# A change to a kernel

A Trainium2 kernel in raw Bass. Each change is traced through the code before it is run; then its result is given, and at the end why.

## The inputs

From the reference program:

~~~python
kernel_name = 'mk_perceiver_d1_seqx_r2_46bd22'
~~~

The reference program's inputs, by name, type and shape:

~~~text
x: float32 [16, 64, 2048]
ctx_4096: float32 [16, 1601, 2048]
L0_xattn_conv_w: float32 [1, 2, 7]
L0_xattn_bn_gamma: float32 [1]
L0_xattn_bn_beta: float32 [1]
L0_attn_wq: float32 [2048, 2048]
L0_attn_wk: float32 [2048, 512]
L0_attn_wv: float32 [2048, 512]
L0_attn_wo: float32 [2048, 2048]
L0_ffn_gate_w: float32 [8, 2048]
L0_ffn_base_w: float32 [2048, 2048]
L0_ffn_base_b: float32 [2048]
L0_ffn_lora_A: float32 [8, 16, 2048]
L0_ffn_lora_B: float32 [8, 2048, 16]
~~~

## The kernel

This version passes the check below. Parts that the changes do not touch are left out, as marked.

~~~python
import numpy as np
import concourse.bass as bass
import concourse.mybir as mybir
F32 = mybir.dt.float32
F32R = mybir.dt.float32r
BF16 = mybir.dt.bfloat16
ALU = mybir.AluOpType
ACT = mybir.ActivationFunctionType
AX = mybir.AxisListType
B, C, L, CM = 16, 64, 2048, 1601
K = 38
NT = 16
# ... lines 13 to 20 stand in the diff
    for p in range(128):
        if p >= 1:
            c[p - 1, C_SHL + p] = 1.0
        if p <= 126:
# ... lines 25 to 32 stand in the diff
    c[:, C_COS:C_COS + 64] = np.cos(ang)[:, d // 2].T
    c[:, C_SIN:C_SIN + 64] = np.where(d % 2 == 0, -1.0, 1.0)[:, None] * np.sin(ang)[:, d // 2].T
    e = np.arange(8)
    c[:, C_TRI:C_TRI + 64] = (e[None, :] < e[:, None]).astype(np.float32).reshape(1, 64)
# ... lines 37 to 42 stand in the diff
        self.q = {n: [] for n in ("vector", "scalar", "gpsimd", "tensor", "sync")}
        self.sem = {n: nc.alloc_semaphore("s_" + n) for n in ("vector", "scalar", "gpsimd", "tensor")}
        self.count = {n: 0 for n in self.sem}
        self.dcount = {}
    def op(self, eng, fn, waits):
        self.count[eng] += 1
        self.q[eng].append((waits, fn, self.sem[eng], 1))
        return (self.sem[eng], self.count[eng])
    def V(self, fn, *w):
        return self.op("vector", fn, w)
    def A(self, fn, *w):
        return self.op("scalar", fn, w)
    def P(self, fn, *w):
        return self.op("gpsimd", fn, w)
    def T(self, fn, *w):
        return self.op("tensor", fn, w)
    def D(self, eng, sem, out, in_, *w):
# ... lines 60 to 65 stand in the diff
            for t in waits:
# ... lines 67 to 75 stand in the diff
    x2d = nc.dram_tensor("x2d", [128, 2, NT, HT], F32).ap()
    base = (nc.sbuf_base + 63) // 64 * 64
    names = [0]
    def at(off, shape, dt=F32):
        names[0] += 1
        return nc.alloc_sbuf_tensor_at(f"t{names[0]}", [128] + shape, dt, offset=base + off)
    KB = 1024
    top = [128 * KB]
    def sb(shape, dt=F32):
        n = 1
        for s in shape:
            n *= s
        n *= 2 if dt == BF16 else 4
        off = top[0]
        top[0] += (n + 31) // 32 * 32
        return at(off, shape, dt)
    def sem(n):
        return nc.alloc_semaphore(n)
    XN = at(0, [2, NT, HT])
    ATH = at(0, [NT, HT], F32R)
    ATL = at(32 * KB, [NT, HT], F32R)
    AF0 = at(0, [NT, HT])
    AF1 = at(32 * KB, [NT, HT])
    XF0 = at(64 * KB, [NT, HT])
    XF1 = at(96 * KB, [NT, HT])
# ... lines 101 to 120 stand in the diff
    SB = [sb([HT]) for _ in range(2)]
    PTs = [sb([HT]) for _ in range(2)]
    qr_off = top[0]
    qr = [sb([HT]) for _ in range(2)]
# ... lines 125 to 161 stand in the diff
    d_r = [sem(f"d_r{i}") for i in range(NR)]
    d_w = [sem(f"d_w{i}") for i in range(3)]
    d_xr = [sem("d_xr0"), sem("d_xr1")]
    d_s = sem("d_s"); d_s2 = sem("d_s2"); d_rc = [sem("d_rc0"), sem("d_rc1")]
    d_o = [sem("d_o0"), sem("d_o1")]
    d_ln = sem("d_ln")
    ones = cst[:, C_ONES:C_ONES + 128]
    ident = cst[:, C_ID:C_ID + 128]
    k_c = Q.D("sync", d_c, cst[:, :], cst_d)
    k_c = Q.D("sync", d_c, w16[:, 0:14], cw)
# ... lines 172 to 177 stand in the diff
    def bc(ap, n):
        return ap.rearrange("p (a n) -> p a n", a=1).to_broadcast([128, n, HT])
    def layernorm(x, scratch, bank, waits, bank_free):
        k = V(lambda e: e.tensor_reduce(R1[:, :], over_t(x[:, :, :]), AX.X, ALU.add), *waits)
        k = T(lambda e: e.matmul(bank[:, :], ones, R1[:, :], start=True, stop=True), k, bank_free, k_c)
        k = V(lambda e: e.tensor_scalar(Mn[:, :], bank[:, :], 1.0 / L, None, ALU.mult), k)
        a = V(lambda e: e.tensor_tensor(x[:, 0:11, :], x[:, 0:11, :], bc(Mn[:, :], 11), ALU.subtract), k)
        b = P(lambda e: e.tensor_tensor(x[:, 11:16, :], x[:, 11:16, :], bc(Mn[:, :], 5), ALU.subtract), k)
        k1 = A(lambda e: e.activation(scratch[:, 0:11, :], x[:, 0:11, :], ACT.Square), a)
        k2 = A(lambda e: e.activation(scratch[:, 11:16, :], x[:, 11:16, :], ACT.Square), b)
        k = V(lambda e: e.tensor_reduce(R1[:, :], over_t(scratch[:, :, :]), AX.X, ALU.add), k1, k2)
        k = T(lambda e: e.matmul(bank[:, :], ones, R1[:, :], start=True, stop=True), k)
        k = V(lambda e: e.tensor_scalar(Mn[:, :], bank[:, :], 1.0 / L, EPS, ALU.mult, ALU.add), k)
        bf = k
# ... lines 192 to 248 stand in the diff
    kl = T(lambda e: e.matmul(PA[1][:, 0:192].rearrange("p (g t) -> p g t", t=3), cst[:, C_SHL:C_SHL + 128],
                              st[:, :, 13:16], start=True, stop=True), k)
    kr = T(lambda e: e.matmul(PA[2][:, 0:192].rearrange("p (g t) -> p g t", t=3), cst[:, C_SHR:C_SHR + 128],
                              st[:, :, 0:3], start=True, stop=True), k)
    kl = V(lambda e: e.tensor_copy(Yp[:, :, 0:3], PA[1][:, 0:192].rearrange("p (g t) -> p g t", t=3)), kl)
    k = V(lambda e: e.tensor_copy(Yp[:, :, 19:22], PA[2][:, 0:192].rearrange("p (g t) -> p g t", t=3)), kr)
    Zf = Z[:, :, :].rearrange("p s (b t) -> p (s b) t", t=NT)
    for ch in range(2):
        for tap in range(7):
            src = Yp[:, ch * 32:ch * 32 + 32, tap:tap + 16]
# ... lines 259 to 263 left out
    def total(src, col):
        k1 = V(lambda e: e.tensor_reduce(sc[:, col + 2:col + 4], src, AX.X, ALU.add), k)
        k2 = T(lambda e: e.matmul(PA[1][:, 0:2], ones, sc[:, col + 2:col + 4], start=True, stop=True), k1)
# ... lines 267 to 275 left out
    for s in range(2):
        k = V(lambda e, s=s: e.tensor_scalar(Z[:, s, :], Z[:, s, :], sc[:, 12 + s:13 + s], w16[:, 14:15],
                                             ALU.mult, ALU.mult), k)
    k = V(lambda e: e.tensor_scalar(Z[:, :, :], Z[:, :, :], w16[:, 15:16], 0.0, ALU.add, ALU.max), k)
    k = A(lambda e: e.activation(Zt[:, :, :], Z[:, :, :], ACT.Exp, scale=-1.0), k)
    k = V(lambda e: e.tensor_scalar(Zt[:, :, :], Zt[:, :, :], 1.0, None, ALU.add), k)
    k = V(lambda e: e.reciprocal(A12[:, :, :], Zt[:, :, :]), k)
    k = V(lambda e: e.tensor_tensor(Dm, A12[:, 0, :].rearrange("p (b t) -> p b t", t=NT),
# ... lines 284 to 315 stand in the diff
        r, s = n % 3, n % NH_
        k = Q.D("sync", d_w[r], raw[r][:, 0:nk, :], src, wst["raw"][r])
        rr, hh, ll = raw[r][:, 0:nk, :], wh[s][:, 0:nk, :], wlo[s][:, 0:nk, :]
        k = A(lambda e: e.activation(hh, rr, ACT.Copy), k, wst["wf"][s])
        k = P(lambda e: e.tensor_tensor(ll, rr, hh.bitcast(F32), ALU.subtract), k, wst["wf"][s])
        wst["raw"][r] = k
        return s, k
    pend = []
    def order(items):
        for it in items:
            pend.append(it)
# ... lines 327 to 333 left out
    def project(X, xk, extra=None):
# ... lines 335 to 343 left out
            def fn(e, c=c, s=s, nk=nk):
                for q in range(nk):
                    kt = 4 * c + q
                    xh, xl = (XHx[:, kt, :], XLx[:, kt, :]) if c < 4 else (extra[0][:, :], extra[1][:, :])
                    e.matmul(bank[:, :], wh[s][:, q, :], xl, start=(c == 0 and q == 0), stop=False)
                    e.matmul(bank[:, :], wlo[s][:, q, :], xh, start=False, stop=False)
                    m = e.matmul(bank[:, :], wh[s][:, q, :], xh, start=False, stop=(c == total_ - 1 and q == nk - 1))
                return m
# ... lines 352 to 354 left out
    def wblock(w, nb, extra=False):
        src = w[nb]
        out_ = [(src[:, 4 * c:4 * c + 4, :], 4) for c in range(4)]
# ... lines 358 to 360 left out
    def lnsplit(x, scratch, hi, lo_, waits):
        i = pan[0] % 3
        pan[0] += 1
        k, bf_ = layernorm(x, scratch, PA[i], waits, pa_free[i])
        pa_free[i] = bf_
        a = V(lambda e: e.tensor_tensor(x[:, 0:11, :], x[:, 0:11, :], bc(Rs[:, :], 11), ALU.mult), k)
        b_ = P(lambda e: e.tensor_tensor(x[:, 11:16, :], x[:, 11:16, :], bc(Rs[:, :], 5), ALU.mult), k)
        a1 = A(lambda e: e.activation(hi[:, 0:8, :], x[:, 0:8, :], ACT.Copy), a)
# ... lines 369 to 375 stand in the diff
        sinb = cst[:, C_SIN:C_SIN + 64].rearrange("p (a n) -> p a n", a=1).to_broadcast([128, 8, 64])
        def v3(ap):
            return ap.rearrange("p (a n) -> p a n", n=64)
        a = V(lambda e: e.stream_shuffle(qs[:, :], bank[:, :], swap), k, rope_free[0])
        b_ = V(lambda e: e.tensor_tensor(v3(t1[:, :]), v3(bank[:, :]), cosb, ALU.mult), k, rope_free[0])
        c = P(lambda e: e.tensor_tensor(v3(qs[:, :]), v3(qs[:, :]), sinb, ALU.mult), a)
        d = P(lambda e: e.tensor_tensor(dst, t1[:, :], qs[:, :], ALU.add), b_, c, dst_free)
        rope_free[0] = d
        return d, b_
# ... lines 385 to 441 stand in the diff
        return b_
    def qkv_attention(X, xk, region_free, at_free):
        for nb in range(4):
            order(wblock(wqkv, 16 + nb))
        for nb in range(4):
            order(wblock(wqkv, 20 + nb))
        for nb in range(16):
            order(wblock(wqkv, nb))
# ... lines 450 to 457 left out
        def vturn(j, kx):
            def fn(e):
                for tb in range(4):
                    m = e.transpose(PT[j % 2][:, tb * 128:tb * 128 + 128], SB[j % 2][:, tb * 128:tb * 128 + 128], ident)
                return m
# ... lines 463 to 470 left out
            kx = V(lambda e, j=j, bank=bank: e.tensor_copy(SB[j % 2][:, :], bank[:, :]), k, st_["SB"][j % 2], region_free)
# ... lines 472 to 476 left out
        last = None
        for i in range(18):
            if i >= 2:
                pt = transpose_p(i - 2, sco.pop(i - 2))
            if i < 16:
# ... lines 482 to 486 left out
                kq, bf_ = rope(qr[i % 2][:, :], bank, k, st_["qr"][i % 2] or region_free)
                pa_free[pi] = bf_
                kqs = kq if i == 0 else kq
            if i >= 2:
                last = times_v(i - 2, pt, kvs[-1], at_free)
            if i >= 1 and i <= 16:
                sco[i - 1] = qk_scores(i - 1, kprev, kks[-1])
# ... lines 494 to 501 stand in the diff
        kst = None
        for nb in range(16):
            s = rcn[0] % 2
            rcn[0] += 1
            kr_ = Q.D("sync", d_rc[s], rc[s][:, :], x1d[:, h, nb, :], rc_free[s], k_sx1)
            i, bank, k = project(X, [xk])
            k = V(lambda e, s=s, bank=bank: e.tensor_tensor(ev[s][:, :], bank[:, :], rc[s][:, :], ALU.add), k, kr_, ev_free[s])
# ... lines 509 to 519 left out
        def fn(e):
            for tb in range(4):
                for kt in range(16):
                    xh = XHx[:, kt, tb * 128:tb * 128 + 128]
                    xl = XLx[:, kt, tb * 128:tb * 128 + 128]
                    o_ = b1[:, tb * 8:tb * 8 + 8]
                    e.matmul(o_, xl, gwh[:, kt, :], start=(kt == 0), stop=False)
                    e.matmul(o_, xh, gwl[:, kt, :], start=False, stop=False)
                    m = e.matmul(o_, xh, gwh[:, kt, :], start=False, stop=(kt == 15))
            return m
# ... lines 530 to 535 left out
        for tb in range(4):
# ... lines 537 to 572 left out
    def ffn_half(h, X, xk, need, x2k):
# ... lines 574 to 576 left out
        for nb in range(16):
            s = rcn[0] % 2
            rcn[0] += 1
            kr_ = Q.D("sync", d_rc[s], rc[s][:, :], x2d[:, h, nb, :], rc_free[s], *x2k)
            i, bank, k = project(X, [xk], (lgh, lgl, kl_))
            k = V(lambda e, s=s, bank=bank, nb=nb: e.scalar_tensor_tensor(
                ev[s][:, :], bank[:, :], bbs[:, nb:nb + 1], rc[s][:, :], ALU.add, ALU.add), k, kr_, ev_free[s])
            pa_free[i] = k
            rc_free[s] = k
# ... lines 586 to 593 stand in the diff
    kat, kxd = qkv_attention(XX, [k], k_x1[1], k_x1[1])
    kl1 = Q.D("sync", d_ln, XF0[:, :, :], x1d[:, 1, :, :], k_sx1, kxd)
    k1 = lnsplit(XF0, XF1[:, :, :], XH_, XL_, [kl1])
    ks2, kwo = wo_half(0, AX2, kat)
    kat2, kxd2 = qkv_attention(XX, [k1], None, kwo)
    kl2 = Q.D("sync", d_ln, XF0[:, :, :], x2d[:, 0, :, :], *ks2, kxd2)
    k2 = lnsplit(XF0, XF1[:, :, :], XH_, XL_, [kl2])
# ... lines 601 to 606 left out
    with nc.Block() as block:
        @block.sync
        def _(e):
# ... lines 610 to 623 left out
def layout(x, ctx_4096, conv_w, gamma, beta, wq, wk, wv, wo, gate_w, base_w, base_b, lora_A, lora_B):
# ... lines 625 to 627 left out
    xt = ac(x.reshape(2, HT, 128, NT).transpose(2, 0, 3, 1))
    ctxT = ac(ctx.transpose(0, 2, 1))
# ... lines 630 to 632 left out
    wqkv = ac(w.reshape(128, NT, 24, 128).transpose(2, 0, 1, 3))
    wo_ = ac(f(wo)[cols, :].reshape(16, 128, 128, NT).transpose(3, 1, 0, 2))
    la = f(lora_A).reshape(128, L).T
    wl = ac(la.reshape(128, NT, 128))
    bw = f(base_w).T.reshape(128, NT, 128, NT).transpose(3, 0, 1, 2)
    lb = f(lora_B).transpose(0, 2, 1).reshape(128, 128, NT).transpose(2, 0, 1)
    wb = ac(np.concatenate([bw, lb[:, :, None, :]], axis=2))
    gw = ac(f(gate_w).T.reshape(128, NT, 8))
# ... lines 641 to 647 stand in the diff
    from concourse.bass_utils import run_bass_kernel_spmd
    arrays = layout(x, ctx_4096, L0_xattn_conv_w, L0_xattn_bn_gamma, L0_xattn_bn_beta, L0_attn_wq, L0_attn_wk,
                    L0_attn_wv, L0_attn_wo, L0_ffn_gate_w, L0_ffn_base_w, L0_ffn_base_b, L0_ffn_lora_A,
# ... lines 651 to 653 left out
    out = nc.dram_tensor("out", [128, 2, NT, HT], F32, kind="ExternalOutput").ap()
# ... lines 655 to 658 left out
~~~

## The check

Each version is built for the chip and then run in the instruction-level simulator with its race detector on. The run must end, and the outputs must be finite and agree with the reference within bounds. A version can fail by a data race, a semaphore race, a deadlock, NaN or inf, wrong values, a read of memory that it has not written, or a refusal by the build. The simulator fills memory that was never written with NaN and refuses most reads of bytes that still belong to an earlier tile.

## Change 1, to the kernel above

~~~diff
--- before.py
+++ after.py
@@ -13,8 +13,11 @@
 HT = 512
 HB = 8
 EPS = 1e-5
+FMAX = 3.4028234663852886e38
+TINY = 1e-20
+U32 = mybir.dt.uint32
 NEG = -1.0e30
-C_ONES, C_SHL, C_SHR, C_ID, C_MASK, C_COS, C_SIN, C_TRI, C_SEL, C_END = 0, 128, 256, 384, 512, 640, 704, 768, 832, 960
+C_ONES, C_SHL, C_SHR, C_ID, C_MASK, C_COS, C_SIN, C_TRI, C_SEL, C_IOTA, C_END = 0, 128, 256, 384, 512, 576, 640, 704, 768, 896, 960
 def constants():
     c = np.zeros((128, C_END), np.float32)
     c[:, C_ONES:C_ONES + 128] = 1.0
@@ -25,8 +28,8 @@
             c[p + 1, C_SHR + p] = 1.0
         c[p, C_ID + p] = 1.0
     q = np.arange(128)
-    ok = (q[:, None] // 64 == q[None, :] // 64) & (q[None, :] <= q[:, None])
-    c[:, C_MASK:C_MASK + 128] = np.where(ok, 0.0, NEG)
+    c[:, C_MASK:C_MASK + 64] = np.where(np.arange(64)[None, :] <= q[:, None] % 64, 0.0, NEG)
+    c[:, C_IOTA:C_IOTA + 64] = np.arange(64)[None, :]
     freqs = (np.float32(1.0) / np.float32(10000.0) ** (np.arange(0, 64, 2, dtype=np.float32) / np.float32(64))).astype(np.float32)
     ang = np.outer(np.arange(64, dtype=np.float32), freqs).astype(np.float32)
     d = q % 64
@@ -37,6 +40,9 @@
     for k in range(8):
         c[k, C_SEL + 16 * k:C_SEL + 16 * k + 16] = 1.0
     return c
+def row_numbers():
+    p, b, t = np.meshgrid(np.arange(128), np.arange(B), np.arange(NT), indexing="ij")
+    return (b * L + p * NT + t + 1).astype(np.float32).reshape(128, B * NT)
 class Queues:
     def __init__(self, nc):
         self.nc = nc
@@ -60,6 +66,8 @@
         self.dcount[sem] = self.dcount.get(sem, 0) + 16
         self.q[eng].append((w, lambda e: e.dma_start(out, in_), sem, 16))
         return (sem, self.dcount[sem])
+    def last(self, eng):
+        return (self.sem[eng], self.count[eng])
     def emit(self, eng, e):
         seen = {}
         for waits, fn, sem, inc in self.q[eng]:
@@ -67,9 +75,10 @@
                 if t is not None and seen.get(t[0], 0) < t[1]:
                     e.wait_ge(t[0], t[1])
                     seen[t[0]] = t[1]
-            if fn is not None:
-                fn(e).then_inc(sem, inc)
-def build(nc, ctxT, xT, cw, bn, cst_d, wqkv, wo, wl, wb, gw, bb, out):
+            if fn is None:
+                continue
+            fn(e).then_inc(sem, inc)
+def build(nc, ctxT, xT, cw, bn, cst_d, rn, wqkv, wo, wl, wb, gw, bb, out):
     Q = Queues(nc)
     V, A, P, T = Q.V, Q.A, Q.P, Q.T
     x1d = nc.dram_tensor("x1d", [128, 2, NT, HT], F32).ap()
@@ -101,20 +110,39 @@
     XL_ = at(64 * KB, [NT, HT], F32R)
     XH_ = at(96 * KB, [NT, HT], F32R)
     AL_ = ATL
-    NR = 3
-    RS = (2 * CM * 4 + 63) // 64 * 64
-    ring = [at(64 * KB + i * RS, [2, CM]) for i in range(NR)]
+    NR = 8
+    RS = (CM * 4 + 63) // 64 * 64
+    ring = [at(64 * KB + i * RS, [CM]) for i in range(NR)]
     o = 64 * KB + NR * RS
-    o = (o + 63) // 64 * 64
-    crc = at(o, [NT, C]); o += 4096
-    sbc = at(o, [NT, C]); o += 4096
-    tk = at(o, [2, 40]); o += 320
-    cnd = at(o, [2, C]); o += 512
-    gtb = at(o, [C]); o += 256
-    eqb = at(o, [C]); o += 256
-    prb = at(o, [C]); o += 256
-    sm = at(o, [8]); o += 64
-    assert o <= 128 * KB
+    Mb = []
+    for i in range(3):
+        Mb.append(at(o, [CM], BF16))
+        o += 3232
+    scr = at(o, [CM], BF16); o += 3232
+    L4 = at(o, [2, NT, 4])
+    dq = [at(o + 256 * y, [NT, 7], BF16) for y in range(2)]
+    o += 512
+    L2 = at(o, [2, NT, 2]); o += 256
+    nT = at(o, [2, 2]); o += 32
+    assert o <= 128 * KB, o
+    G = ring[0]
+    pend_ = at(64 * KB + RS + 3 * KB + 256, [1])
+    w256 = at(64 * KB + RS, [256])
+    oh = at(64 * KB + RS + KB, [256], U32)
+    c64 = at(64 * KB + RS + 2 * KB, [64])
+    eqb = at(64 * KB + RS + 2 * KB + 256, [64])
+    prb = at(64 * KB + RS + 2 * KB + 512, [64])
+    tk = at(64 * KB + RS + 2 * KB + 768, [40])
+    sm = at(64 * KB + RS + 3 * KB, [16])
+    idx = at(64 * KB + RS + 3 * KB + 64, [1], U32)
+    fl2 = at(64 * KB + RS + 3 * KB + 128, [4])
+    flu = at(64 * KB + RS + 3 * KB + 192, [2], U32)
+    ke = at(64 * KB + 2 * RS, [NT, C], U32)
+    kf2 = at(64 * KB + 3 * RS, [NT, C])
+    crc = [at(64 * KB + i * 4 * KB, [NT, C]) for i in range(2)]
+    sbc = [at(72 * KB + i * 4 * KB, [NT, C]) for i in range(2)]
+    jnk = at(80 * KB, [C])
+    Yp = at(88 * KB, [4 * B, 22])
     mask_off = top[0]
     kT = sb([4, HT])
     Vt = sb([4, HT])
@@ -125,37 +153,44 @@
     qs_off = top[0]
     qs = sb([HT])
     t1 = sb([HT])
-    assert top[0] - mask_off >= 32 * KB
-    mask = at(mask_off, [B, NT, C], BF16)
     raw = [sb([4, 128]) for _ in range(3)]
     wh = [sb([4, 128], F32R) for _ in range(4)]
     wlo = [sb([4, 128], F32R) for _ in range(4)]
     cst = sb([C_END])
     Mn = sb([HT])
     Rs = sb([HT])
+    r1_off = top[0]
     R1 = sb([HT])
-    tx_off = top[0]
+    thr = at(r1_off, [B, NT])
+    cut = at(r1_off + KB, [B, NT])
     rc = [sb([HT]) for _ in range(2)]
     ev = [sb([HT]) for _ in range(2)]
+    assert top[0] - mask_off >= 64 * KB
+    cand = at(mask_off, [B, NT, C])
+    lsq = [at(mask_off + 60 * KB + 2 * KB * i, [HT]) for i in range(2)]
+    gwr = at(mask_off + 56 * KB, [NT, 8])
     stat_off = top[0]
     stat = sb([4, B, NT])
+    flg = at(stat_off, [B, NT])
+    rid = at(stat_off + KB, [B, NT])
+    v8 = at(stat_off + 2 * KB, [2, NT, 8])
+    cnt = at(stat_off + 3 * KB, [3, 2, NT])
+    ins = at(stat_off + 3 * KB + 384, [3, 2, NT], U32)
+    identb = at(stat_off + 3 * KB + 768, [128], BF16)
     lgh = at(stat_off, [HT], F32R)
     lgl = at(stat_off + 2 * KB, [HT], F32R)
     t2 = at(qs_off, [HT])
-    gwr = sb([NT, 8])
     gwh = sb([NT, 8], F32R)
     gwl = sb([NT, 8], F32R)
     bbs = sb([NT])
     w16 = sb([16])
     sc = sb([160])
     assert top[0] <= nc.sbuf_usable_end - base, top[0]
-    Yp = at(64 * KB, [4 * B, 22])
-    Z = at(64 * KB + 4 * B * 22 * 4, [2, 256])
-    Zt = at(64 * KB + 4 * B * 22 * 4 + 2048, [2, 256])
-    A12 = at(64 * KB + 4 * B * 22 * 4 + 4096, [2, 256])
+    Z = at(88 * KB + 4 * B * 22 * 4, [2, 256])
+    Zt = at(88 * KB + 4 * B * 22 * 4 + 2048, [2, 256])
+    A12 = at(88 * KB + 4 * B * 22 * 4 + 4096, [2, 256])
     Dm = stat[:, 0, :, :]
     A2 = stat[:, 1, :, :]
-    tx = [at(tx_off + 4096 * i, [NT, C]) for i in range(2)]
     ps = [nc.alloc_psum_tensor(f"ps{i}", [128, 512], F32) for i in range(8)]
     PA, PS_, PT, PO = ps[0:3], ps[3:5], ps[5:7], ps[7]
     d_c = sem("d_c"); d_x = [sem("d_x0"), sem("d_x1")]
@@ -172,6 +207,7 @@
     k_c = Q.D("sync", d_c, w16[:, 14:16], bn)
     k_c = Q.D("sync", d_c, bbs[:, :], bb)
     k_c = Q.D("sync", d_c, gwr[:, :, :], gw)
+    k_c = Q.D("sync", d_c, rid[:, :, :], rn.rearrange("p (b t) -> p b t", t=NT))
     k_x = [Q.D("sync", d_x[h], XN[:, h, :, :], xT[:, h, :, :]) for h in range(2)]
     def over_t(ap):
         return ap.rearrange("p t n -> p n t")
@@ -192,57 +228,277 @@
         k = A(lambda e: e.activation(R1[:, :], Mn[:, :], ACT.Sqrt), k)
         k = V(lambda e: e.reciprocal(Rs[:, :], R1[:, :]), k)
         return k, bf
-    k_xn = []
-    bf = None
-    for h in range(2):
-        x = XN[:, h, :, :]
-        k, bf = layernorm(x, (XF0 if h == 0 else XF1)[:, :, :], PA[0], [k_x[h]] + k_xn, bf)
-        a = V(lambda e, x=x: e.tensor_tensor(x[:, 0:11, :], x[:, 0:11, :], bc(Rs[:, :], 11), ALU.mult), k)
-        b = P(lambda e, x=x: e.tensor_tensor(x[:, 11:16, :], x[:, 11:16, :], bc(Rs[:, :], 5), ALU.mult), k)
-        k_xn += [a, b]
-    freed = [None] * NR
-    free_all = None
-    k_prev = k_xn[-2]
-    k_cs = None
-    k_tile = None
+    kgh = A(lambda e: e.activation(gwh[:, :, :], gwr[:, :, :], ACT.Copy), k_c)
+    k_gw = V(lambda e: e.tensor_tensor(gwl[:, :, :], gwr[:, :, :], gwh[:, :, :].bitcast(F32), ALU.subtract), kgh)
+    k_idb = V(lambda e: e.tensor_copy(identb[:, :], ident), k_c)
+    def ln0():
+        sq = [None, None]
+        b0 = None
+        for h in range(2):
+            x = XN[:, h, :, :]
+            def total_of(e, x=x):
+                for t in range(NT):
+                    m = e.matmul(ps[6][:, :], ones, x[:, t, :], start=(t == 0), stop=(t == NT - 1))
+                return m
+            k = T(total_of, k_x[h], k_c, b0)
+            km = A(lambda e: e.activation(Mn[:, :], ps[6][:, :], ACT.Copy, scale=1.0 / L), k,
+                   Q.last("gpsimd") if h else None)
+            for t in range(NT):
+                xt = x[:, t, :]
+                k1 = P(lambda e, xt=xt: e.tensor_tensor(xt, xt, Mn[:, :], ALU.subtract), km)
+                k2 = P(lambda e, xt=xt, t=t: e.tensor_tensor(lsq[t % 2][:, :], xt, xt, ALU.mult), k1, sq[t % 2])
+                yield
+                sq[t % 2] = T(lambda e, t=t: e.matmul(ps[7][:, :], ones, lsq[t % 2][:, :],
+                                                      start=(t == 0), stop=(t == NT - 1)), k2, b0 if t == 0 else None)
+            k = V(lambda e: e.tensor_scalar(Mn[:, :], ps[7][:, :], 1.0 / L, EPS, ALU.mult, ALU.add), sq[1])
+            b0 = k
+            k = A(lambda e: e.activation(Mn[:, :], Mn[:, :], ACT.Sqrt), k)
+            k = V(lambda e: e.reciprocal(Rs[:, :], Mn[:, :]), k)
+            for t in range(NT):
+                xt = x[:, t, :]
+                P(lambda e, xt=xt: e.tensor_tensor(xt, xt, Rs[:, :], ALU.mult), k)
+                if t % 2:
+                    yield
+        yield
+    NG = B * NT // 2
+    bankf = [None] * 6
+    bankn = [0]
+    mbf = [None] * 3
+    mbn = [0]
+    freed = [[] for _ in range(NR)]
+    kl, kA, kB, kC, kD, kv8 = {}, {}, {}, {}, {}, {}
+    kcp = {}
+    SHRINK = float(np.float32(1.0) - np.float32(2.0 ** -24))
+    k_scr = [None]
+    k_thr = V(lambda e: e.memset(thr[:, :, :], FMAX))
+    k_cut = V(lambda e: e.memset(cut[:, :, :], float(C)))
+    small_free = [[], []]
+    def where(n):
+        return n // NT % 2, n % NT
+    def load(n):
+        s = n % NR
+        b, t = n // NT, n % NT
+        kl[n] = Q.D("sync", d_r[s], ring[s][:, :], ctxT[b].rearrange("(p t) c -> p t c", t=NT)[:, t, :], *freed[s])
+    def cand_copy(n):
+        b, t = n // NT, n % NT
+        kcp[n] = P(lambda e, n=n, b=b, t=t: e.tensor_copy(cand[:, b, t, :], ring[n % NR][:, 0:C]), kl[n],
+                   k_gw if b >= 14 else None, k_ln0[0] if b == 15 else None)
+    def stage_a(g):
+        for n in (2 * g, 2 * g + 1):
+            y, t = where(n)
+            if t == 0:
+                for w in small_free[y]:
+                    pass
+            k = V(lambda e, n=n, y=y, t=t: e.max(v8[:, y, t, :], ring[n % NR][:, 0:C]), kl[n], *small_free[y])
+        y, t = where(2 * g)
+        k = V(lambda e, y=y, t=t, g=g: e.tensor_scalar(nT[:, g % 2, :], v8[:, y, t:t + 2, 3], TINY, -1.0,
+                                                       ALU.max, ALU.mult), k, kA.get(g - 2))
+        for n in (2 * g, 2 * g + 1):
+            y, t = where(n)
+            k_scr[0] = A(lambda e, n=n, y=y, t=t, g=g: e.activation(
+                scr[:, :], ring[n % NR][:, :], ACT.Sign, bias=nT[:, g % 2, n % 2:n % 2 + 1], scale=SHRINK,
+                accum_out=cnt[:, 0, y, t:t + 1]), k, k_scr[0])
+        kA[g] = k_scr[0]
+    def count(n, step, sc_ap, kw):
+        m = mbn[0] % 3
+        mbn[0] += 1
+        q = bankn[0] % 6
+        bankn[0] += 1
+        y, t = where(n)
+        k = V(lambda e, m=m, n=n: e.tensor_scalar(Mb[m][:, :], ring[n % NR][:, :], sc_ap, None, ALU.is_gt), kw, mbf[m])
+        kc = k
+        def fn(e, m=m, q=q):
+            for c in range(13):
+                w = min(128, CM - 128 * c)
+                mm = e.matmul(ps[q][:, 0:w], identb[:, :], Mb[m][:, 128 * c:128 * c + w], start=(c == 0), stop=(c == 12))
+            return mm
+        k = T(fn, k, bankf[q], k_idb)
+        mbf[m] = k
+        return q, k, kc, (y, t, step)
+    def gather_counts(lst):
+        for q, k, _, (y, t, step) in lst:
+            k_scr[0] = bankf[q] = A(lambda e, q=q, y=y, t=t, step=step: e.activation(
+                scr[:, 0:128], ps[q][:, 0:128], ACT.Copy, accum_out=cnt[:, step, y, t:t + 1]), k, k_scr[0])
+        return k_scr[0]
+    def narrow(y, t, step, bound, kin, dst, src, half):
+        k = V(lambda e: e.tensor_scalar(ins[:, step, y, t:t + 2], cnt[:, step, y, t:t + 2], bound, None, ALU.is_lt), kin)
+        V(lambda e: e.tensor_copy(dst, src[:, :, 0:half]))
+        k = Q.last("vector")
+        w = ins[:, step, y, t:t + 2].rearrange("p (a n) -> p a n", n=1).to_broadcast([128, 2, half])
+        return V(lambda e: e.copy_predicated(dst, w, src[:, :, half:2 * half]), k)
+    cB, cC = {}, {}
+    def stage_b(g):
+        y, t = where(2 * g)
+        k = narrow(y, t, 0, 2.0 * K - CM - 1.0, kA[g], L4[:, y, t:t + 2, :], v8[:, y, t:t + 2, :], 4)
+        cB[g] = [count(n, 1, L4[:, y, n % NT, 1:2], k) for n in (2 * g, 2 * g + 1)]
+    def stage_c(g):
+        y, t = where(2 * g)
+        k = narrow(y, t, 1, float(K), kB[g], L2[:, y, t:t + 2, :], L4[:, y, t:t + 2, :], 2)
+        cC[g] = [count(n, 2, L2[:, y, n % NT, 0:1], k) for n in (2 * g, 2 * g + 1)]
+        for i, n in enumerate((2 * g, 2 * g + 1)):
+            freed[n % NR] = [cC[g][i][2], kcp[n]]
+    def stage_d(b):
+        y = b % 2
+        i1, i2, i3 = (ins[:, s_, y, :] for s_ in range(3))
+        v4, f = v8[:, y, :, 3], flg[:, b, :]
+        k = V(lambda e: e.tensor_scalar(i3, cnt[:, 2, y, :], float(K), None, ALU.is_lt), kC[(b + 1) * NT // 2 - 1])
+        k = V(lambda e: e.copy_predicated(thr[:, b, :], i1, v4), k)
+        k = V(lambda e: e.copy_predicated(thr[:, b, :], i2, L4[:, y, :, 1]), k)
+        k = V(lambda e: e.copy_predicated(thr[:, b, :], i3, L2[:, y, :, 0]), k)
+        r0, r1 = cnt[:, 0, y, :], cnt[:, 1, y, :]
+        e7 = dq[y]
+        k = V(lambda e: e.tensor_tensor(f, i1, i2, ALU.mult), k)
+        k = V(lambda e: e.tensor_tensor(f, f, i3, ALU.mult), k)
+        k = V(lambda e: e.scalar_tensor_tensor(r0, v4, TINY, i1, ALU.is_lt, ALU.mult), k)
+        k = V(lambda e: e.tensor_tensor(f, f, r0, ALU.max), k)
+        k = V(lambda e: e.tensor_scalar(i1, v4.bitcast(U32), 0x7FFFFF, None, ALU.bitwise_and), k)
+        k = V(lambda e: e.tensor_scalar(r0, i1, float(0x7FFFFF), None, ALU.is_equal), k)
+        k = V(lambda e: e.tensor_tensor(f, f, r0, ALU.max), k)
+        k = V(lambda e: e.tensor_tensor(e7[:, :, :], v8[:, y, :, 0:7], v8[:, y, :, 1:8], ALU.is_equal), k)
+        k = V(lambda e: e.tensor_reduce(r1, e7[:, :, :], AX.X, ALU.max), k)
+        k = V(lambda e: e.tensor_tensor(f, f, r1, ALU.max), k)
+        small_free[y] = [k]
+        return k
+    bg = ln0()
+    k_ln0 = [None]
+    next_load = 0
+    for n in range(NR):
+        load(n)
+    next_load = NR
+    for i in range(NG + 3):
+        if i < NG:
+            stage_a(i)
+            cand_copy(2 * i)
+            cand_copy(2 * i + 1)
+        for _ in range(2):
+            if bg is not None and next(bg, 1) == 1:
+                bg = None
+                k_ln0[0] = Q.last("gpsimd")
+        if 1 <= i <= NG:
+            stage_b(i - 1)
+        if 2 <= i <= NG + 1:
+            stage_c(i - 2)
+            for n in (2 * (i - 2), 2 * (i - 2) + 1):
+                if n + NR < B * NT:
+                    load(n + NR)
+        if 1 <= i <= NG:
+            kB[i - 1] = gather_counts(cB[i - 1])
+        if 2 <= i <= NG + 1:
+            kC[i - 2] = gather_counts(cC[i - 2])
+        if i >= 3 and (i - 3) % 8 == 7:
+            k_d = stage_d((i - 3) // 8)
+    k_srch = k_d
+    k_scp = Q.last("gpsimd")
+    f_s, h_s, g_s, gd_s, w_s = sem("f_s"), sem("h_s"), sem("g_s"), sem("gd_s"), sem("w_s")
+    rows = ctxT.rearrange("b l c -> (b l) c")
+    def chain(e):
+        n = [0]
+        def do(ins_):
+            n[0] += 1
+            ins_.then_inc(w_s, 1)
+            e.wait_ge(w_s, n[0])
+        return do
+    thf, ctf, flf, rif = (x_[:, :, :].rearrange("p b t -> p (b t)") for x_ in (thr, cut, flg, rid))
+    def pick(e, do):
+        do(e.tensor_reduce(fl2[:, 0:1], flf, AX.X, ALU.max))
+        do(e.tensor_tensor(w256[:, :], flf, rif, ALU.mult))
+        do(e.tensor_reduce(sm[:, 8:9], w256[:, :], AX.X, ALU.max))
+        do(e.tensor_scalar(sm[:, 9:10], sm[:, 8:9], -1.0, 0.0, ALU.add, ALU.max))
+        do(e.tensor_copy(idx[:, :], sm[:, 9:10]))
+        e.sem_clear(w_s)
+        e.sem_inc(f_s, 1)
+    def open_rows_v(e):
+        do = chain(e)
+        do(e.memset(fl2[:, :], 0.0))
+        do(e.memset(sm[:, 10:11], -FMAX))
+        do(e.memset(sm[:, 11:12], 0.0))
+        pick(e, do)
+        def head():
+            e.wait_ge(h_s, 1)
+            e.sem_clear(h_s)
+            return e.value_load(flu[0:1, 0:1])
+        with e.While(head):
+            e.wait_ge(gd_s, 1)
+            e.sem_clear(gd_s)
+            do = chain(e)
+            do(e.tensor_copy(c64[:, :], G[:, 0:C]))
+            for r in range(5):
+                do(e.max(tk[:, 8 * r:8 * r + 8], G[:, :]))
+                if r < 4:
+                    do(e.match_replace(G[:, :], tk[:, 8 * r:8 * r + 8], G[:, :], -FMAX))
+            T38 = tk[:, K - 1:K]
+            do(e.tensor_scalar(w256[:, 0:40], tk[:, :], T38, None, ALU.is_gt, ALU.add, accum_out=sm[:, 0:1]))
+            do(e.tensor_scalar(sm[:, 1:2], sm[:, 0:1], -1.0, float(K), ALU.mult, ALU.add))
+            do(e.tensor_scalar(eqb[:, :], c64[:, :], T38, None, ALU.is_equal))
+            do(e.tensor_tensor_scan(prb[:, :], cst[:, C_ONES:C_ONES + C], eqb[:, :], 0.0, ALU.mult, ALU.add))
+            do(e.tensor_scalar(eqb[:, :], prb[:, :], sm[:, 1:2], None, ALU.is_le, ALU.add, accum_out=sm[:, 2:3]))
+            do(e.tensor_scalar(sm[:, 3:4], sm[:, 2:3], float(C), None, ALU.is_lt))
+            do(e.tensor_tensor(fl2[:, 1:2], fl2[:, 1:2], sm[:, 3:4], ALU.max))
+            do(e.tensor_scalar(oh[:, :], rif, sm[:, 8:9], None, ALU.is_equal))
+            do(e.copy_predicated(thf, oh[:, :], T38.to_broadcast([128, 256])))
+            do(e.copy_predicated(ctf, oh[:, :], sm[:, 2:3].to_broadcast([128, 256])))
+            do(e.copy_predicated(flf, oh[:, :], sm[:, 11:12].to_broadcast([128, 256])))
+            pick(e, do)
+        with e.If(e.value_load(flu[0:1, 1:2])):
+            do = chain(e)
+            for b in range(B):
+                cb = cand[:, b, :, :]
+                tb = thr[:, b, :].rearrange("p (t a) -> p t a", a=1).to_broadcast([128, NT, C])
+                ub = cut[:, b, :].rearrange("p (t a) -> p t a", a=1).to_broadcast([128, NT, C])
+                io = cst[:, C_IOTA:C_IOTA + C].rearrange("p (a c) -> p a c", a=1).to_broadcast([128, NT, C])
+                do(e.tensor_tensor(kf2[:, :, :], cb, tb, ALU.is_equal))
+                do(e.tensor_tensor(ke[:, :, :], io, ub, ALU.is_ge))
+                do(e.tensor_tensor(ke[:, :, :], ke[:, :, :], kf2[:, :, :], ALU.mult))
+                do(e.copy_predicated(cb, ke[:, :, :], sm[:, 10:11].rearrange("p (a n) -> p a n", n=1)
+                                     .to_broadcast([128, NT, C])))
+            e.sem_clear(w_s)
+        return e.tensor_copy(sm[:, 12:13], sm[:, 11:12])
+    def open_rows_p(e):
+        def head():
+            e.wait_ge(f_s, 1)
+            e.sem_clear(f_s)
+            e.partition_all_reduce(fl2[:, 2:4], fl2[:, 0:2], 128, bass.bass_isa.ReduceOp.max).then_inc(g_s, 1)
+            e.wait_ge(g_s, 1)
+            e.tensor_copy(flu[:, :], fl2[:, 2:4]).then_inc(g_s, 1)
+            e.wait_ge(g_s, 2)
+            e.sem_clear(g_s)
+            e.sem_inc(h_s, 1)
+            return e.value_load(flu[0:1, 0:1])
+        with e.While(head):
+            e.indirect_dma_start(G[:, :], None, rows, bass.IndirectOffsetOnAxis(ap=idx[:, 0:1], axis=0))\
+                .then_inc(d_g, 16)
+            e.wait_ge(d_g, 16)
+            e.dma_reset(range(d_g.num, d_g.num + 1))
+            e.sem_clear(d_g)
+            e.sem_inc(gd_s, 1)
+        return e.memset(pend_[:, :], 0.0)
+    d_g = sem("d_g")
+    k_open = V(open_rows_v, k_srch, k_scr[0], k_scp, Q.last("tensor"))
+    k_pool = P(open_rows_p)
+    cb_free = [None, None]
+    k_st = []
     for b in range(B):
-        for tp in range(8):
-            s = (b * 8 + tp) % NR
-            k_l = Q.D("sync", d_r[s], ring[s][:, :, :],
-                      ctxT[b].rearrange("(p t) c -> p t c", t=NT)[:, 2 * tp:2 * tp + 2, :], freed[s], *k_xn)
-            for u in range(2):
-                t = 2 * tp + u
-                r = ring[s][:, u, :]
-                kc = A(lambda e, r=r, u=u: e.activation(cnd[:, u, :], r[:, 0:C], ACT.Copy), k_l, k_tile)
-                k = kc
-                for i in range(5):
-                    k = V(lambda e, r=r, i=i, u=u: e.max(tk[:, u, 8 * i:8 * i + 8], r), k, k_l)
-                    if i < 4:
-                        k = V(lambda e, r=r, i=i, u=u: e.match_replace(r, tk[:, u, 8 * i:8 * i + 8], r, -3.0e38), k)
-                freed[s] = k
-                thr = tk[:, u, K - 1:K]
-                k = V(lambda e, thr=thr, u=u: e.tensor_scalar(prb[:, 0:40], tk[:, u, :], thr, None, ALU.is_gt, ALU.add,
-                                                         accum_out=sm[:, 0:1]), k)
-                k = V(lambda e: e.tensor_scalar(sm[:, 1:2], sm[:, 0:1], -1.0, float(K), ALU.mult, ALU.add), k)
-                k = V(lambda e, thr=thr, u=u: e.tensor_scalar(eqb[:, :], cnd[:, u, :], thr, None, ALU.is_equal), k)
-                k = V(lambda e, thr=thr, u=u: e.tensor_scalar(gtb[:, :], cnd[:, u, :], thr, None, ALU.is_gt), k)
-                k = V(lambda e: e.tensor_tensor_scan(prb[:, :], cst[:, C_ONES:C_ONES + C], eqb[:, :], 0.0,
-                                                     ALU.mult, ALU.add), k)
-                k = V(lambda e: e.scalar_tensor_tensor(prb[:, :], prb[:, :], sm[:, 1:2], eqb[:, :],
-                                                       ALU.is_le, ALU.mult), k)
-                k = V(lambda e, b=b, t=t: e.tensor_tensor(mask[:, b, t, :], prb[:, :], gtb[:, :], ALU.add), k)
-                k_tile = k
+        y = b % 2
         xb = XN[:, b // HB, :, (b % HB) * C:(b % HB) * C + C]
-        mb = mask[:, b, :, :]
-        k1 = P(lambda e, xb=xb, mb=mb: e.tensor_tensor(crc[:, :, :], mb, xb, ALU.mult), k_tile, k_cs)
-        k2 = P(lambda e, xb=xb: e.tensor_tensor(sbc[:, :, :], xb, crc[:, :, :], ALU.subtract), k1)
-        V(lambda e, b=b: e.tensor_reduce(stat[:, 0, b, :], crc[:, :, :], AX.X, ALU.max), k1)
-        V(lambda e, b=b: e.tensor_reduce(stat[:, 1, b, :], sbc[:, :, :], AX.X, ALU.max), k2)
-        V(lambda e, b=b: e.tensor_reduce(stat[:, 2, b, :], crc[:, :, :], AX.X, ALU.add), k1)
-        k_cs = V(lambda e, b=b: e.tensor_reduce(stat[:, 3, b, :], sbc[:, :, :], AX.X, ALU.add), k2)
-    k_ph1 = k_cs
+        cb = cand[:, b, :, :]
+        tb = thr[:, b, :].rearrange("p (t a) -> p t a", a=1).to_broadcast([128, NT, C])
+        k = V(lambda e, cb=cb, tb=tb: e.tensor_tensor(cb, cb, tb, ALU.is_ge), k_open, k_pool)
+        k1 = P(lambda e, xb=xb, cb=cb, y=y: e.tensor_tensor(crc[y][:, :, :], cb, xb, ALU.mult), k, *(cb_free[y] or []))
+        k2 = P(lambda e, xb=xb, y=y: e.tensor_tensor(sbc[y][:, :, :], xb, crc[y][:, :, :], ALU.subtract), k1)
+        for t in range(NT):
+            ka = A(lambda e, b=b, y=y, t=t: e.activation(jnk[:, :], crc[y][:, t, :], ACT.Copy,
+                                                         accum_out=stat[:, 2, b, t:t + 1]), k1, k_scr[0])
+            k_scr[0] = ka
+        k_st.append((b, y, k1, k2, ka))
+        if b >= 1 or b == B - 1:
+            for (b_, y_, k1_, k2_, ka_) in ([k_st[b - 1]] if b < B - 1 else k_st[b - 1:]):
+                V(lambda e, b=b_, y=y_: e.tensor_reduce(stat[:, 0, b, :], crc[y][:, :, :], AX.X, ALU.max), k1_)
+                V(lambda e, b=b_, y=y_: e.tensor_reduce(stat[:, 1, b, :], sbc[y][:, :, :], AX.X, ALU.max), k2_)
+                k_cs = V(lambda e, b=b_, y=y_: e.tensor_reduce(stat[:, 3, b, :], sbc[y][:, :, :], AX.X, ALU.add), k2_)
+                cb_free[y_] = [k_cs, ka_]
+    k_cs2 = k_scr[0]
     Y4 = Yp[:, :, :].rearrange("p (f b) t -> p f b t", f=4)
-    k = V(lambda e: e.tensor_scalar(stat[:, 2, :, :], stat[:, 2, :, :], 1.0 / C, C / K, ALU.mult, ALU.mult), k_cs)
+    k = V(lambda e: e.tensor_scalar(stat[:, 2, :, :], stat[:, 2, :, :], 1.0 / C, C / K, ALU.mult, ALU.mult), k_cs, k_cs2)
     k = V(lambda e: e.tensor_scalar(stat[:, 3, :, :], stat[:, 3, :, :], 1.0 / C, C / (C - K), ALU.mult, ALU.mult), k)
     st = stat[:, :, :, :].rearrange("p f b t -> p (f b) t")
     kk = V(lambda e: e.tensor_copy(Yp[:, :, 3:19], st), k)
@@ -284,32 +540,29 @@
                                     A12[:, 1, :].rearrange("p (b t) -> p b t", t=NT), ALU.subtract), k)
     k_g = V(lambda e: e.tensor_copy(A2, A12[:, 1, :].rearrange("p (b t) -> p b t", t=NT)), k)
     k_xr = [Q.D("sync", d_xr[h], (XF0, XF1)[h][:, :, :], xT[:, h, :, :], k_g) for h in range(2)]
-    last = None
     k_x1 = []
-    free = [None, None]
+    adds = []
     for b in range(B):
         h = b // HB
         xr = (XF0, XF1)[h][:, :, (b % HB) * C:(b % HB) * C + C]
         xb = XN[:, h, :, (b % HB) * C:(b % HB) * C + C]
         dm = Dm[:, b, :].rearrange("p (t a) -> p t a", a=1).to_broadcast([128, NT, C])
         a2 = A2[:, b, :].rearrange("p (t a) -> p t a", a=1).to_broadcast([128, NT, C])
-        u = tx[b % 2][:, :, :]
-        mb = mask[:, b, :, :]
-        k = V(lambda e, u=u, mb=mb, dm=dm: e.tensor_tensor(u, mb, dm, ALU.mult), k_g, free[b % 2])
+        u = cand[:, b, :, :]
+        k = V(lambda e, u=u, dm=dm: e.tensor_tensor(u, u, dm, ALU.mult), k_g)
         k = V(lambda e, u=u, a2=a2: e.tensor_tensor(u, u, a2, ALU.add), k)
         k = P(lambda e, u=u, xb=xb: e.tensor_tensor(u, u, xb, ALU.mult), k)
-        if last:
-            lu, lx, lk, lh, lb = last
-            free[lb] = V(lambda e, lu=lu, lx=lx: e.tensor_tensor(lx, lx, lu, ALU.add), lk, k_xr[lh])
-            if b == HB:
-                k_x1.append(free[lb])
-        last = (u, xr, k, h, b % 2)
-    lu, lx, lk, lh, lb = last
-    k_x1.append(V(lambda e: e.tensor_tensor(lx, lx, lu, ALU.add), lk, k_xr[1]))
+        adds.append((u, xr, k, h))
+        if b > 0 or b == B - 1:
+            for lu, lx, lk, lh in adds[:len(adds) if b % HB == HB - 1 else -1]:
+                kx = V(lambda e, lu=lu, lx=lx: e.tensor_tensor(lx, lx, lu, ALU.add), lk, k_xr[lh])
+            adds = adds[len(adds):] if b % HB == HB - 1 else adds[-1:]
+        if b % HB == HB - 1:
+            k_x1.append(kx)
     k_sx1 = [Q.D("sync", d_s, x1d[:, h, :, :], (XF0, XF1)[h][:, :, :], k_x1[h]) for h in range(2)]
     k_sx1 = k_sx1[1]
     NH_ = len(wh)
-    wst = {"n": 0, "raw": [None] * 3, "wf": [None] * NH_}
+    wst = {"n": 0, "raw": [k_x1[1]] * 3, "wf": [k_x1[1]] * NH_}
     def chunk(src, nk):
         n = wst["n"]
         wst["n"] += 1
@@ -369,7 +622,7 @@
         a2_ = A(lambda e: e.activation(hi[:, 8:16, :], x[:, 8:16, :], ACT.Copy), a, b_)
         V(lambda e: e.tensor_tensor(lo_[:, 0:8, :], x[:, 0:8, :], hi[:, 0:8, :].bitcast(F32), ALU.subtract), a1)
         return V(lambda e: e.tensor_tensor(lo_[:, 8:16, :], x[:, 8:16, :], hi[:, 8:16, :].bitcast(F32), ALU.subtract), a2_)
-    maskc = cst[:, C_MASK:C_MASK + 128].rearrange("p (a n) -> p a n", a=1).to_broadcast([128, 4, 128])
+    maskc = cst[:, C_MASK:C_MASK + 64].rearrange("p (a n) -> p a n", a=1).to_broadcast([128, 8, 64])
     swap = [i ^ 1 for i in range(32)]
     def rope(dst, bank, k, dst_free):
         cosb = cst[:, C_COS:C_COS + 64].rearrange("p (a n) -> p a n", a=1).to_broadcast([128, 8, 64])
@@ -385,57 +638,52 @@
     rope_free = [None]
     st_ = {"S": [None] * 2, "PT": [None] * 2, "O": None, "SB": [None] * 2, "PTs": [None] * 2, "qr": [None] * 2}
     def qk_scores(i, kq, kk_):
-        j = i // 4
-        toks = []
-        for s in range(2):
-            def fn(e, s=s):
-                for pr in range(4):
-                    m = e.matmul(PS_[s][:, pr * 128:pr * 128 + 128],
-                                 qr[i % 2][64 * s:64 * s + 64, pr * 128:pr * 128 + 128],
-                                 kT[64 * s:64 * s + 64, j, pr * 128:pr * 128 + 128], start=True, stop=True)
-                return m
-            k = T(fn, kq, kk_, st_["S"][s])
-            if s == 1:
-                st_["qr"][i % 2] = k
-            p3 = SB[s][:, :].rearrange("p (a n) -> p a n", n=128)
-            s3 = PS_[s][:, :].rearrange("p (a n) -> p a n", n=128)
-            b0 = 16 + s * 16
-            k = V(lambda e, p3=p3, s3=s3: e.scalar_tensor_tensor(p3, s3, 0.125, maskc, ALU.mult, ALU.add), k, st_["SB"][s])
-            st_["S"][s] = k
-            k = V(lambda e, p3=p3, b0=b0: e.tensor_reduce(sc[:, b0:b0 + 4], p3, AX.X, ALU.max), k)
-            mx = sc[:, b0:b0 + 4].rearrange("p (a n) -> p a n", n=1).to_broadcast([128, 4, 128])
-            k = V(lambda e, p3=p3, mx=mx: e.tensor_tensor(p3, p3, mx, ALU.subtract), k)
-            k = A(lambda e, s=s: e.activation(SB[s][:, :], SB[s][:, :], ACT.Exp), k)
-            k = V(lambda e, p3=p3, b0=b0: e.tensor_reduce(sc[:, b0 + 4:b0 + 8], p3, AX.X, ALU.add), k)
-            k = V(lambda e, b0=b0: e.reciprocal(sc[:, b0 + 8:b0 + 12], sc[:, b0 + 4:b0 + 8]), k)
-            rr = sc[:, b0 + 8:b0 + 12].rearrange("p (a n) -> p a n", n=1).to_broadcast([128, 4, 128])
-            k = P(lambda e, p3=p3, rr=rr: e.tensor_tensor(p3, p3, rr, ALU.mult), k)
-            toks.append(k)
-        return toks
-    def transpose_p(i, toks):
-        out_ = []
-        for s in range(2):
-            def fn(e, s=s):
-                for pr in range(4):
-                    m = e.transpose(PT[s][:, pr * 128:pr * 128 + 128], SB[s][:, pr * 128:pr * 128 + 128], ident)
-                return m
-            k = T(fn, toks[s], st_["PT"][s])
-            st_["SB"][s] = k
-            k = A(lambda e, s=s: e.activation(PTs[s][:, :], PT[s][:, :], ACT.Copy), k, st_["PTs"][s])
-            st_["PT"][s] = k
-            out_.append(k)
-        return out_
-    def times_v(i, toks, kv, at_free):
-        j = i // 4
-        def fn(e, s):
+        j, s = i // 4, i % 2
+        def fn(e):
+            for bb_ in range(HB):
+                for hf in range(2):
+                    r = slice(64 * hf, 64 * hf + 64)
+                    c = slice(64 * bb_, 64 * bb_ + 64)
+                    m = e.matmul(PS_[s][r, c], qr[s][r, c], kT[r, j, c], start=True, stop=True)
+            return m
+        k = T(fn, kq, kk_, st_["S"][s])
+        st_["qr"][s] = k
+        p3 = SB[s][:, :].rearrange("p (a n) -> p a n", n=64)
+        s3 = PS_[s][:, :].rearrange("p (a n) -> p a n", n=64)
+        b0 = 16 + s * 32
+        k = V(lambda e: e.scalar_tensor_tensor(p3, s3, 0.125, maskc, ALU.mult, ALU.add), k, st_["SB"][s])
+        st_["S"][s] = k
+        k = V(lambda e: e.tensor_reduce(sc[:, b0:b0 + 8], p3, AX.X, ALU.max), k)
+        mx = sc[:, b0:b0 + 8].rearrange("p (a n) -> p a n", n=1).to_broadcast([128, 8, 64])
+        k = V(lambda e: e.tensor_tensor(p3, p3, mx, ALU.subtract), k)
+        k = A(lambda e: e.activation(SB[s][:, :], SB[s][:, :], ACT.Exp), k)
+        k = V(lambda e: e.tensor_reduce(sc[:, b0 + 8:b0 + 16], p3, AX.X, ALU.add), k)
+        k = V(lambda e: e.reciprocal(sc[:, b0 + 16:b0 + 24], sc[:, b0 + 8:b0 + 16]), k)
+        rr = sc[:, b0 + 16:b0 + 24].rearrange("p (a n) -> p a n", n=1).to_broadcast([128, 8, 64])
+        return V(lambda e: e.tensor_tensor(p3, p3, rr, ALU.mult), k)
+    def transpose_p(i, tok):
+        s = i % 2
+        def fn(e):
             for pr in range(4):
-                m = e.matmul(PO[64 * s:64 * s + 64, pr * 128:pr * 128 + 128],
-                             Vt[:, pr, (2 * j + s) * 64:(2 * j + s) * 64 + 64],
-                             PTs[s][:, pr * 128:pr * 128 + 128], start=True, stop=True)
+                m = e.transpose(PT[s][:, pr * 128:pr * 128 + 128], SB[s][:, pr * 128:pr * 128 + 128], ident)
             return m
-        for s in range(2):
-            k = T(lambda e, s=s: fn(e, s), toks[s], kv, st_["O"] if s == 0 else None)
-            st_["PTs"][s] = k
+        k = T(fn, tok, st_["PT"][s])
+        st_["SB"][s] = k
+        k = A(lambda e: e.activation(PTs[s][:, :], PT[s][:, :], ACT.Copy), k, st_["PTs"][s])
+        st_["PT"][s] = k
+        return k
+    def times_v(i, tok, kv, at_free):
+        j, s = i // 4, i % 2
+        def fn(e):
+            for bb_ in range(HB):
+                pr, r = bb_ // 2, slice(64 * (bb_ % 2), 64 * (bb_ % 2) + 64)
+                for hf in range(2):
+                    m = e.matmul(PO[64 * hf:64 * hf + 64, 64 * bb_:64 * bb_ + 64],
+                                 Vt[r, pr, (2 * j + hf) * 64:(2 * j + hf) * 64 + 64],
+                                 PTs[s][r, pr * 128 + 64 * hf:pr * 128 + 64 * hf + 64], start=True, stop=True)
+            return m
+        k = T(fn, tok, kv, st_["O"])
+        st_["PTs"][s] = k
         a = A(lambda e: e.activation(ATH[:, i, :], PO[:, :], ACT.Copy), k, at_free)
         b_ = V(lambda e: e.tensor_tensor(ATL[:, i, :], PO[:, :], ATH[:, i, :].bitcast(F32), ALU.subtract), a)
         st_["O"] = b_
@@ -494,8 +742,8 @@
             kprev = kq
         return last, k_x_done
     rcn = [0]
-    rc_free = [None, None]
-    ev_free = [None, None]
+    rc_free = [k_x1[1]] * 2
+    ev_free = [k_x1[1]] * 2
     def wo_half(h, X, xk):
         for nb in range(16):
             order(wblock(wo, nb))
@@ -586,8 +834,6 @@
             ev_free[s] = Q.D("sync", d_o[s], out[:, h, nb, :], ev[s][:, :], k)
         return k
     Zg = at(qr_off, [544])
-    ka = A(lambda e: e.activation(gwh[:, :, :], gwr[:, :, :], ACT.Copy), k_c)
-    k_gw = V(lambda e: e.tensor_tensor(gwl[:, :, :], gwr[:, :, :], gwh[:, :, :].bitcast(F32), ALU.subtract), ka)
     XX = (XH_, XL_)
     AX2 = (ATH, ATL)
     k = lnsplit(XF0, AF0[:, :, :], XH_, XL_, [k_sx1])
@@ -641,7 +887,7 @@
     bb = ac(f(base_b).reshape(128, NT))
     cw = ac(np.broadcast_to(f(conv_w).reshape(1, 14), (128, 14)))
     bn = ac(np.broadcast_to(np.concatenate([f(gamma), f(beta)]).reshape(1, 2), (128, 2)))
-    return dict(ctxT=ctxT, xT=xt, cw=cw, bn=bn, cst=constants(), wqkv=wqkv, wo=wo_, wl=wl, wb=wb, gw=gw, bb=bb)
+    return dict(ctxT=ctxT, xT=xt, cw=cw, bn=bn, cst=constants(), rn=row_numbers(), wqkv=wqkv, wo=wo_, wl=wl, wb=wb, gw=gw, bb=bb)
 def kernel(x, ctx_4096, L0_xattn_conv_w, L0_xattn_bn_gamma, L0_xattn_bn_beta, L0_attn_wq, L0_attn_wk, L0_attn_wv,
            L0_attn_wo, L0_ffn_gate_w, L0_ffn_base_w, L0_ffn_base_b, L0_ffn_lora_A, L0_ffn_lora_B):
     import concourse.bacc as bacc
~~~

### Trace

1. The diff in order:
 - Constants: C_MASK shrinks to 64 columns and C_IOTA is added. C_END stays 960. `row_numbers` and the `rn` input are new.
 - Queues: `last` is added. `emit` skips entries whose fn is None.
 - 64..128 KB region: `ring` has 8 slots of [CM]. Mb, scr, L4, dq, L2 and nT are new, as are aliases inside slots 1 to 3, crc/sbc pairs and a moved Yp.
 - Upper region: `mask` (BF16) is replaced by `cand` (F32) at `mask_off`. `lsq` and `gwr` are placed inside it. thr and cut alias R1, and flg, rid, v8, cnt, ins and identb alias stat.
 - Phase 1: ln0 becomes a generator on P, T, A and V. Top-38 becomes a counting search, and a While/If repair section uses f_s, h_s, g_s, gd_s, w_s and d_g.
 - The x1 update works in cand. The wst, rc_free and ev_free lists start at `k_x1[1]`.
 - Attention uses 64x64 blocks with single-bank scores. gwh and gwl move earlier.

2. 64..128 KB sum. RS = (6404+63)//64*64 = 6464, and 8 slots make 51712. o = 65536+51712 = 117248. Three Mb of 3232 give 126944, and scr gives 130176. L4 is 512 bytes to 130688, L2 reaches 130944 and nT 130976. The limit is 131072, so the assert holds. dq[y] lies on L4[y] (256 bytes each). `e7` is written in stage_d after `copy_predicated(thr..., L4[:, y, :, 1])` in the same k chain. The next L4[y] write is two batches later. Closed.

3. Slot 1 aliases end at 3 KB + 256 + 4 = 3332 bytes, below 6464. ke and kf2 are 4096 bytes in slots 2 and 3. They are used only after k_open, which waits `k_srch, k_scr[0], k_scp, Q.last("tensor")`. Closed.

4. stat aliases: flg 0..1 KB, rid 1..2 KB, v8 2..3 KB, cnt 3072..3456, ins 3456..3840, identb 3840..4096. They fit in 4096 bytes. rid is the last DMA on d_c, and k_idb waits for that full count on the vector queue. Closed.

5. Upper region, in KB from `mask_off`. kT and Vt have 4*512*4 = 8 each, reaching 16. SB 4 reaches 20, PTs 24, qr 28, and qs and t1 32, which agrees with the removed `assert top[0] - mask_off >= 32 * KB`. Three raw of 2 reach 38, four wh reach 46 and four wlo reach 54. cst has 960*4 = 3840 bytes: 54..57.75. Mn is 57.75..59.75, Rs 59.75..61.75, R1 61.75..63.75. rc and ev reach 71.75.

6. `cand = at(mask_off, [B, NT, C])` is F32: 16*16*64*4 = 65536 bytes, 0..64. Question: does the 64 KB assert protect the live buffers? It asks only whether 71.75 >= 64. It does not exclude cst, Mn, Rs and R1, which all lie below 64. So cand[13] (52..56) and cand[14] (56..60) lie on cst, and cand[15] (60..64) lies on Rs and R1, where thr and cut are.

7. Test of the smallest case, gwr at `mask_off + 56 * KB`, 512 bytes. Relative to cst this starts 2048 bytes in, so it is columns 512..639, holding C_MASK and C_COS. The writers are:
 `k_c = Q.D("sync", d_c, cst[:, :], cst_d)`
 `k_c = Q.D("sync", d_c, gwr[:, :, :], gw)`
 Neither passes a wait. D appends only the waits handed to it, as its printed tail shows (`self.q[eng].append((w, ...` ). No token is given here. The Trainium skill's DMA page, "Two DMAs through the same engine are not ordered", says queue order is not an ordering of writes and only the completion semaphore is. Two unordered writes therefore hit the same 512 bytes in each partition on every schedule.

8. Second pair: thr is at 61.75..62.75. `k_thr = V(lambda e: e.memset(thr...))` has no waits. lsq[1] is at 62..64 and is written by P in ln0: `e.tensor_tensor(lsq[t % 2][:, :], xt, xt, ALU.mult), k1, sq[t % 2]`. k1 comes from P after km (A after T). None of these waits on the thr memset directly. The T matmul waits k_x[0], k_c and b0=None, none of which is V. Bytes 62..62.75 are written by V and P. The cut memset (62.75..63.75) has the same overlap.

9. Third pair: lsq[0] at 60..62 overlaps Rs. At h=0 Rs is written by V after sq[1], so that part is ordered, and P reads Rs before the next lsq write in P's program order. At h=1, however, `lsq[0]` overwrites only after those reads have been issued, and km's `Q.last("gpsimd")` waits for them. km closes it.

10. cand_copy for b=13, t=8 onward: P writes 54..56, which holds C_ONES to C_ID. It waits only kl[n]. ln0 takes 49 yields at two per iteration and ends near i=24, so its readers of ones are done by then. identb is already a copy. Nothing reloads cst, so later `ones`, the SHL/SHR shifts, the cosines and the mask all read what cand then holds. That alone would wreck the values. For b=15 the copies overwrite thr and cut before the comparison reads them.

11. Space: 131072+73472+4096+512+512+64+64+640 = 210432. The passing version held another 512 bytes for gwr and kept the same 960-column cst, and its top was higher. No new refusal arises here.

12. Attention. In qk_scores hf=0 uses rows 0..63 and writes partitions 0..63, and hf=1 uses and writes 64..127, so the quadrants differ. In times_v the row tile alternates with `bb_ % 2` while the same partitions of bank PO are written. The PSUM page warns that two row tiles must not write one bank and quadrant at once. This is a possible further conflict, met much later.

13. Repair section: f_s, h_s, g_s and gd_s follow an inc, wait, clear handshake with one setter each. fl2's next write by V comes after h_s or gd_s. In head, P reads flu after h_s is raised while V also only reads it. No fault is found here.

14. Ranking. The unordered cst and gwr loads come first and do not depend on schedule. The thr/lsq overlap between V and P follows, then the loss of cst and thr to cand. A build refusal of one of the many new instructions remains possible but nothing printed shows it. The forecast is a data race in the opening loads or the first phase.

Verdict before the run: it fails with a data race (chance of passing: 3 in 100).

### Result

The version failed with a data race.

~~~text
RaceCondition: Single-core race (core 0)
WRITE(t80_128) without proper synchronization with prior op WRITE(t67_115) that updates d_c to 16, but this WRITE only waited on d_c >= 0. Both are SDMA packets (numbered per (queue, engine) ring, over the whole run, in the order their producers registered them): prior is packets on HWDGE queue of SP (qSPDynamicHW) engines 0,1,2,3,4,5,6,7,8,9,10,11,12,13,14,15 (#0 on engine 0); current is packets on HWDGE queue of SP (qSPDynamicHW) engines 0,1,2,3,4,5,6,7,8,9,10,11,12,13,14,15 (#4 on engine 0): same ring (engine 0), but no packet from #0 up to (not including) #4 carries DMB or WB, and a bit on [cut]
Prior Instruction I-151 :  SP DMACopy out=[dt.float32@t67_115_set:[[960, 128], [1, 960]]] in=[dt.float32@cst_set:[[960, 128], [1, 960]]] queue=qSPDynamicHW mode=Copy oob_is_err=True cce_op=AluOpType.bypass single_packet=False ant_dge_precooked=True  update:S[d_c]+=16
Current Instruction I-155 :  SP DMACopy out=[dt.float32@t80_128_set:[[128, 128], [1, 128]]] in=[dt.float32@gw_set:[[128, 128], [1, 128]]] queue=qSPDynamicHW mode=Copy oob_is_err=True cce_op=AluOpType.bypass single_packet=False ant_dge_precooked=True  update:S[d_c]+=16
~~~

## Why change 1 failed

Another version passed the same check. Against the failing version (the hunks that bear on the fault; 3 others are left out):

~~~diff
--- before.py
+++ after.py
@@ -153,9 +153,15 @@
     qs_off = top[0]
     qs = sb([HT])
     t1 = sb([HT])
-    raw = [sb([4, 128]) for _ in range(3)]
+    raw = [sb([4, 128]) for _ in range(4)]
     wh = [sb([4, 128], F32R) for _ in range(4)]
     wlo = [sb([4, 128], F32R) for _ in range(4)]
+    rc = [sb([HT]) for _ in range(2)]
+    ev = [sb([HT]) for _ in range(2)]
+    assert top[0] - mask_off >= 64 * KB
+    cand = at(mask_off, [B, NT, C])
+    lsq = [at(mask_off + 60 * KB + 2 * KB * i, [HT]) for i in range(2)]
+    gwr = at(mask_off + 56 * KB, [NT, 8])
     cst = sb([C_END])
     Mn = sb([HT])
     Rs = sb([HT])
@@ -163,12 +169,6 @@
     R1 = sb([HT])
     thr = at(r1_off, [B, NT])
     cut = at(r1_off + KB, [B, NT])
-    rc = [sb([HT]) for _ in range(2)]
-    ev = [sb([HT]) for _ in range(2)]
-    assert top[0] - mask_off >= 64 * KB
-    cand = at(mask_off, [B, NT, C])
-    lsq = [at(mask_off + 60 * KB + 2 * KB * i, [HT]) for i in range(2)]
-    gwr = at(mask_off + 56 * KB, [NT, 8])
     stat_off = top[0]
     stat = sb([4, B, NT])
     flg = at(stat_off, [B, NT])
@@ -192,10 +192,10 @@
     Dm = stat[:, 0, :, :]
     A2 = stat[:, 1, :, :]
     ps = [nc.alloc_psum_tensor(f"ps{i}", [128, 512], F32) for i in range(8)]
-    PA, PS_, PT, PO = ps[0:3], ps[3:5], ps[5:7], ps[7]
+    PA, PS_, PT, PO = ps[0:3], ps[3], ps[4:6], ps[6:8]
     d_c = sem("d_c"); d_x = [sem("d_x0"), sem("d_x1")]
     d_r = [sem(f"d_r{i}") for i in range(NR)]
-    d_w = [sem(f"d_w{i}") for i in range(3)]
+    d_w = [sem(f"d_w{i}") for i in range(4)]
     d_xr = [sem("d_xr0"), sem("d_xr1")]
     d_s = sem("d_s"); d_s2 = sem("d_s2"); d_rc = [sem("d_rc0"), sem("d_rc1")]
     d_o = [sem("d_o0"), sem("d_o1")]
@@ -678,14 +678,18 @@
             for bb_ in range(HB):
                 pr, r = bb_ // 2, slice(64 * (bb_ % 2), 64 * (bb_ % 2) + 64)
                 for hf in range(2):
-                    m = e.matmul(PO[64 * hf:64 * hf + 64, 64 * bb_:64 * bb_ + 64],
+                    m = e.matmul(PO[bb_ % 2][64 * hf:64 * hf + 64, 64 * pr:64 * pr + 64],
                                  Vt[r, pr, (2 * j + hf) * 64:(2 * j + hf) * 64 + 64],
                                  PTs[s][r, pr * 128 + 64 * hf:pr * 128 + 64 * hf + 64], start=True, stop=True)
             return m
         k = T(fn, tok, kv, st_["O"])
         st_["PTs"][s] = k
-        a = A(lambda e: e.activation(ATH[:, i, :], PO[:, :], ACT.Copy), k, at_free)
-        b_ = V(lambda e: e.tensor_tensor(ATL[:, i, :], PO[:, :], ATH[:, i, :].bitcast(F32), ALU.subtract), a)
+        for z in range(2):
+            hi = ATH[:, i, :].rearrange("p (a z n) -> p z a n", z=2, n=64)[:, z]
+            lo_ = ATL[:, i, :].rearrange("p (a z n) -> p z a n", z=2, n=64)[:, z]
+            src = PO[z][:, 0:256].rearrange("p (a n) -> p a n", n=64)
+            a = A(lambda e, hi=hi, src=src: e.activation(hi, src, ACT.Copy), k, at_free)
+            b_ = V(lambda e, hi=hi, lo_=lo_, src=src: e.tensor_tensor(lo_, src, hi.bitcast(F32), ALU.subtract), a)
         st_["O"] = b_
         return b_
     def qkv_attention(X, xk, region_free, at_free):
~~~

The message names `t80_128`, the `gwr` tile (128 elements per partition), and `t67_115`, the `cst` tile (960).

Counted from `mask_off`, the tiles up to `wlo` take 16+4+4+4+4+6+8+8 = 54 KB, so `cst` fills 54 to 57.75 KB. `gwr = at(mask_off + 56 * KB, [NT, 8])` lands on `cst` columns 512 to 639, the mask and cosine tables. Both loads go out on `sync` with no wait, and the message reports "only waited on d_c >= 0".

The rule is in the message and the Trainium skill's DMA page: sharing a ring does not order two writes. The passing kernel gave `gwr` its own bytes with `sb([NT, 8])`.

The repair allocates `rc` and `ev` before `cst` and makes `raw` four tiles. The sum before `cst` is then 56+4+4 = 64 KB. `cand`, `lsq` and `gwr` end at or before `cst`, and the 64 KB assert now tests the right span. This is a cure: the bytes no longer overlap.

A chip would be harmed. Whichever load lands last destroys the other's data, and `cand` would later overwrite `cst`, `thr` and `cut` as well (not run).

The trace in hindsight. The forecast was right. Steps 5 to 7 decided it, and the message confirms their pair. Steps 8 and 9 leave out one overlap: `lsq[0]` (60 to 62 KB) also covers the first 256 bytes of `thr` (61.75 to 62 KB). The recount agrees: 71.75 KB, 130976 and 210432 bytes, 49 yields, columns 512 to 639. Step 7 rested on the printed body of D; "only waited on d_c >= 0" agrees with it.

The run stopped before steps 8, 10 and 12 could be tested. The passing version lacks the thr/lsq and cand overlaps of steps 8 and 10. It also lacks the shared PO bank of step 12, because `PO[bb_ % 2]` gives each row tile its own bank. The result does not say whether the failing form would collide on a chip.

To carry over. When a change overlays tiles on a span of sequentially allocated ones, sum the offsets and list every tile below the overlay's end. An assert that the span is long enough does not show that the tiles inside it are dead.
